# A change to a kernel

A Trainium2 kernel in Tile for eight cores. Each change is traced through the code before it is run; then its result is given, and at the end why.

## The inputs

From the reference program:

~~~python
kernel_name = 'mk_xattn_ffn_d1_seqx_r4_1e96a1'
~~~

The reference program's inputs, by name, type and shape, before any split over the cores:

~~~text
x: bfloat16 [4, 512, 256]
ctx_1024: bfloat16 [4, 512, 256]
L0_xattn_Wq: bfloat16 [256, 256]
L0_xattn_Wk: bfloat16 [256, 256]
L0_xattn_Wv: bfloat16 [256, 256]
L0_ffn_router_w: bfloat16 [256, 64]
L0_ffn_router_b: bfloat16 [64]
L0_ffn_w1: bfloat16 [64, 256, 64]
L0_ffn_b1: bfloat16 [64, 64]
L0_ffn_w2: bfloat16 [64, 64, 256]
L0_ffn_b2: bfloat16 [64, 256]
L0_ffn_sw1: bfloat16 [2, 256, 512]
L0_ffn_sb1: bfloat16 [2, 512]
L0_ffn_sw2: bfloat16 [2, 512, 256]
L0_ffn_sb2: bfloat16 [2, 256]
~~~

## The kernel

This version passes the check below.

~~~python
import numpy as np
import ml_dtypes
import concourse.bass as bass
import concourse.tile as tile
from concourse import mybir
from concourse.masks import make_identity
BF = mybir.dt.bfloat16
F32 = mybir.dt.float32
ALU = mybir.AluOpType
ACTF = mybir.ActivationFunctionType
ET = mybir.EngineType
GROUPS = [list(range(8))]
def input_shard_spec():
    return {
        "x": (("core_a", "core_b"), "hbm", None),
        "ctx_1024": (("core_a", "core_b"), None, None),
    }
def _tables():
    i = np.arange(128)
    vec = (2.0 * i + 0.4 * 256) / (1.4 * 256)
    freq = 1.0 / 10000.0 ** (i / 128.0)
    gamma = 0.96875
    def cs(pos, sign):
        amp = gamma ** (sign * pos)[:, None] * vec[None, :] ** (sign * pos / 512.0)[:, None]
        ang = pos[:, None] * freq[None, :]
        return amp * np.cos(ang), amp * np.sin(ang)
    pos = np.arange(256.0)
    cq, sq = cs(pos, 1.0)
    ck, sk = cs(pos, -1.0)
    ca, sa = cs(pos - 256.0, -1.0)
    base = np.concatenate([ck.T, sk.T, cq.T, sq.T], axis=1)
    nat = lambda a: a.reshape(2, 128, 128).transpose(1, 0, 2).reshape(128, 256)
    far = np.concatenate([nat(ca), nat(sa), nat(-sa)], axis=1)
    far = np.stack([np.zeros_like(far), far])
    bf = ml_dtypes.bfloat16
    return base.astype(bf), far.astype(bf)
def kernel(tc, ins, outs):
    nc = tc.nc
    out = outs[0]
    base_np, far_np = _tables()
    base_d = nc.inline_tensor(base_np, name="cbase")
    far_d = nc.inline_tensor(far_np, name="cfar")
    x, ctx = ins["x"], ins["ctx_1024"]
    V, S, G, PE = nc.vector, nc.scalar, nc.gpsimd, nc.tensor
    from contextlib import ExitStack
    with ExitStack() as es:
        sb = es.enter_context(tc.sbuf_pool(name="sb", bufs=1))
        pp = es.enter_context(tc.tile_pool(name="pp", bufs=8, space=bass.MemoryType.PSUM))
        def T(shape, dt, name):
            return sb.tile(shape, dt, name=name)
        def P(shape, dt, name):
            return pp.tile(shape, dt, name=name, tag="ps")
        ctxA = T([128, 2, 256], BF, "ctxA")
        ctxB = T([128, 2, 256], BF, "ctxB")
        wk = T([128, 2, 256], BF, "wk")
        wq = T([128, 2, 256], BF, "wq")
        wv = T([128, 2, 257], BF, "wv")
        xt = T([128, 2, 256], BF, "xt")
        tab = T([128, 4, 256], BF, "tab")
        far = T([128, 3, 256], BF, "far")
        rw = T([128, 2, 64], BF, "rw")
        rb = T([1, 64], BF, "rb")
        b1 = T([128, 2, 16], BF, "b1")
        sb1 = T([128, 8], BF, "sb1")
        b2 = T([128, 2, 256], BF, "b2")
        sb2 = T([2, 256], BF, "sb2")
        sw1 = T([128, 2, 2, 512], BF, "sw1")
        sw2 = T([128, 8, 256], BF, "sw2")
        w1 = [T([128, 2, 32, 64], BF, f"w1{g}") for g in range(2)]
        w2 = [T([128, 16, 256], BF, f"w2{g}") for g in range(2)]
        tokv = lambda a: a.rearrange("(t p) d -> p t d", p=128)
        sp = nc.sync
        with tc.manual_schedule(engines={ET.SP}):
            sp.dma_start(out=ctxA[:], in_=tokv(ctx[0, 0:256, :]))
            sp.dma_start(out=wk[:], in_=tokv(ins["L0_xattn_Wk"][:, :]))
            half = sp.snap(sp.partition_id() % 2)
            sp.dma_start(out=ctxB[:], in_=tokv(ctx[0, bass.ds(half * 256, 256), :]))
            sp.dma_start(out=far[:].rearrange("p a b -> p (a b)"),
                         in_=far_d[bass.ds(half, 1), :, :].rearrange("a p c -> (a p) c"))
            sp.dma_start(out=wv[:, :, 0:256], in_=tokv(ins["L0_xattn_Wv"][:, :]))
            for s in range(2):
                sp.dma_start(out=sw1[:, :, s], in_=ins["L0_ffn_sw1"][s].rearrange("(p k) h -> p k h", p=128))
            sp.dma_start(out=rw[:], in_=ins["L0_ffn_router_w"].rearrange("(p k) e -> p k e", p=128))
            sp.dma_start(out=rb[:], in_=ins["L0_ffn_router_b"].rearrange("(a e) -> a e", a=1))
            sp.dma_start(out=sb1[:], in_=ins["L0_ffn_sb1"].rearrange("s (p j) -> (s p) j", j=8))
            w1v = ins["L0_ffn_w1"].rearrange("e (p k) h -> p k e h", p=128)
            b1v = ins["L0_ffn_b1"].rearrange("e (s j) -> (e s) j", j=16)
            w2v = ins["L0_ffn_w2"].rearrange("e (s j) d -> (e s) j d", j=16)
            b2v = ins["L0_ffn_b2"]
            for c in range(2):
                sp.dma_start(out=w1[0][:, c], in_=w1v[:, c, 0:32])
            for g in range(2):
                sp.dma_start(out=b1[:, g], in_=b1v[g * 128:(g + 1) * 128])
            sp.dma_start(out=sw2[:], in_=ins["L0_ffn_sw2"].rearrange("s (p j) d -> (s p) j d", j=8))
            sp.dma_start(out=sb2[:], in_=ins["L0_ffn_sb2"][:, :])
            sp.dma_start(out=w2[0][:], in_=w2v[0:128])
            for g in range(2):
                sp.dma_start(out=b2[:, g], in_=b2v[g * 32:(g + 1) * 32, :].unsqueeze(1).to_broadcast([32, 4, 256]))
            for c in range(2):
                sp.dma_start(out=w1[1][:, c], in_=w1v[:, c, 32:64])
            sp.dma_start(out=w2[1][:], in_=w2v[128:256])
        ident = T([128, 128], BF, "ident")
        make_identity(nc, ident[:])
        tri = T([128, 128], BF, "tri")
        G.memset(tri[:], 1.0)
        G.affine_select(out=tri[:], in_=tri[:], compare_op=ALU.is_ge, fill=0.0, base=0, pattern=[[1, 128]],
                        channel_multiplier=-1)
        with tc.manual_schedule(engines={ET.PE, ET.Activation, ET.DVE}):
            S.dma_start(out=xt[:], in_=tokv(x[0]))
            S.dma_start(out=wq[:], in_=tokv(ins["L0_xattn_Wq"][:, :]))
            S.dma_start(out=tab[:].rearrange("p a n -> p (a n)"), in_=base_d[:, :])
            avg = T([128, 128], BF, "avg")
            V.memset(avg[:], 1.0 / 256)
            ones = T([2, 128], BF, "ones")
            V.memset(ones[:], 1.0)
            eps = T([128, 1], F32, "eps")
            V.memset(eps[:], 1e-5)
            scr = T([128, 1], F32, "scr")
            S.activation(scr[:], eps[:], ACTF.Sqrt)
            def transposed(src, name):
                ps = P([128, 2, 256], BF, "ps_" + name)
                for t in range(2):
                    for c in range(2):
                        PE.transpose(ps[:, c, t * 128:(t + 1) * 128], src(t, c), ident[:])
                return ps
            def flat(t):
                return lambda a, c: t[:, a, c * 128:(c + 1) * 128]
            psCA = transposed(flat(ctxA), "ca")
            psX = transposed(flat(xt), "x")
            ctxAT = T([128, 2, 256], BF, "ctxAT")
            xT = T([128, 2, 256], BF, "xT")
            ctxBT = T([128, 2, 256], BF, "ctxBT")
            V.tensor_copy(ctxAT[:], psCA[:])
            V.tensor_copy(xT[:], psX[:])
            psA = P([128, 2, 256], F32, "psA")
            for t in range(2):
                for c in range(2):
                    PE.matmul(psA[:, t], lhsT=ctxAT[:, c, t * 128:(t + 1) * 128], rhs=wk[:, c], start=(c == 0), stop=(c == 1))
            psCB = transposed(flat(ctxB), "cb")
            kAs = T([128, 2, 2, 128], BF, "kAs")
            S.copy(kAs[:].rearrange("p e t i -> p t i e"), psA[:].rearrange("p t (i e) -> p t i e", e=2))
            V.tensor_copy(ctxBT[:], psCB[:])
            psM = P([128, 256], F32, "psM")
            for c in range(2):
                PE.matmul(psM[:], lhsT=avg[:], rhs=wq[:, c], start=(c == 0), stop=(c == 1))
            wqc = T([128, 2, 256], BF, "wqc")
            V.tensor_tensor(wqc[:], wq[:], psM[:].unsqueeze(1).to_broadcast([128, 2, 256]), ALU.subtract)
            def project(w, srcT, name):
                ps = P([128, 2, 256], F32, "ps_" + name)
                for eo in range(2):
                    for c in range(2):
                        PE.matmul(ps[:, eo], lhsT=w[:, c, eo::2], rhs=srcT[:, c], start=(c == 0), stop=(c == 1))
                o = T([128, 2, 256], BF, name + "s")
                S.copy(o[:], ps[:])
                return o
            def rotate(o, tb, name):
                t1 = T([128, 2, 256], BF, name + "t1")
                t2 = T([128, 2, 256], BF, name + "t2")
                r = T([128, 2, 256], BF, name + "r")
                V.tensor_tensor(t1[:], o[:], tab[:, tb:tb + 1].to_broadcast([128, 2, 256]), ALU.mult)
                V.tensor_tensor(t2[:], o[:], tab[:, tb + 1:tb + 2].to_broadcast([128, 2, 256]), ALU.mult)
                V.tensor_tensor(r[:, 0], t1[:, 0], t2[:, 1], ALU.subtract)
                V.tensor_tensor(r[:, 1], t1[:, 1], t2[:, 0], ALU.add)
                return r
            kBs = project(wk, ctxBT, "kB")
            a1 = T([128, 2, 2, 128], BF, "a1")
            a2 = T([128, 2, 2, 128], BF, "a2")
            fl = lambda t: t[:].rearrange("p e t i -> p e (t i)")
            V.tensor_tensor(fl(a1), fl(kAs), far[:, 0:1].to_broadcast([128, 2, 256]), ALU.mult)
            V.tensor_tensor(fl(a2), fl(kAs), far[:, 1:3], ALU.mult)
            qs = project(wqc, xT, "q")
            psTT = [P([128, 256], F32, f"psTT{cb}") for cb in range(2)]
            for cb in range(2):
                cs = slice(cb * 128, (cb + 1) * 128)
                for t in range(2):
                    PE.matmul(psTT[cb][:].rearrange("p (e i) -> p e i", e=2), lhsT=ctxA[:, t, cs], rhs=a1[:, :, t], start=(t == 0), stop=False)
                for t in range(2):
                    PE.matmul(psTT[cb][:, 0:128], lhsT=ctxA[:, t, cs], rhs=a2[:, 1, t], start=False, stop=False)
                    PE.matmul(psTT[cb][:, 128:256], lhsT=ctxA[:, t, cs], rhs=a2[:, 0, t], start=False, stop=(t == 1))
            TT = T([128, 2, 256], BF, "TT")
            for cb in range(2):
                S.copy(TT[:, cb], psTT[cb][:])
            kBr = rotate(kBs, 0, "kB")
            wvm = T([128, 2], F32, "wvm")
            V.tensor_reduce(wvm[:], wv[:, :, 0:256], mybir.AxisListType.X, ALU.add)
            V.tensor_scalar(wv[:, :, 256], wvm[:], 1.0 / 256, None, ALU.mult)
            psV = [P([128, 257], F32, f"psV{t}") for t in range(2)]
            for t in range(2):
                for c in range(2):
                    PE.matmul(psV[t][:], lhsT=ctxBT[:, c, t * 128:(t + 1) * 128], rhs=wv[:, c], start=(c == 0), stop=(c == 1))
            Vs = T([128, 2, 257], BF, "Vs")
            qr = rotate(qs, 2, "q")
            psTV = [P([128, 257], F32, f"psTV{eo}") for eo in range(2)]
            TV = T([128, 2, 257], BF, "TV")
            for eo in range(2):
                for cb in range(2):
                    PE.matmul(psTV[eo][:], lhsT=TT[:, cb, eo * 128:(eo + 1) * 128], rhs=wv[:, cb], start=(cb == 0), stop=(cb == 1))
            for t in range(2):
                S.copy(Vs[:, t], psV[t][:])
            for eo in range(2):
                S.copy(TV[:, eo], psTV[eo][:])
            psS = [P([128, 256], F32, "psS0"), P([128, 128], F32, "psS1")]
            for kt in range(2):
                for eo in range(2):
                    PE.matmul(psS[kt][:], lhsT=kBr[:, eo, kt * 128:(kt + 1) * 128], rhs=qr[:, eo, kt * 128:],
                              start=(eo == 0), stop=(eo == 1))
            sc = [T([128, 256], BF, "sc0"), T([128, 128], BF, "sc1")]
            V.tensor_tensor(sc[0][:, 0:128], psS[0][:, 0:128], tri[:], ALU.mult)
            V.tensor_tensor(sc[1][:], psS[1][:], tri[:], ALU.mult)
            S.copy(sc[0][:, 128:], psS[0][:, 128:])
            st = T([128, 2, 6], F32, "st")
            mv = T([128, 2, 2], F32, "mv")
            sd = T([128, 2], F32, "sd")
            rs1 = T([128, 2], F32, "rs1")
            nrs1 = T([128, 2], F32, "nrs1")
            nmx = T([128, 2], F32, "nmx")
            for t in range(2):
                V.bn_stats(st[:, t], xt[:, t])
            for t in range(2):
                V.bn_aggr(mv[:, t], st[:, t])
            S.activation(sd[:], mv[:, :, 1], ACTF.Sqrt, bias=eps[:])
            V.reciprocal(rs1[:], sd[:])
            V.tensor_scalar(nrs1[:], rs1[:], -1.0, None, ALU.mult)
            V.tensor_scalar(nmx[:], mv[:, :, 0], -1.0, None, ALU.mult)
            x1 = [T([128, 256], F32, f"x1{t}") for t in range(2)]
            hn = [T([128, 256], BF, f"hn{t}") for t in range(2)]
            nm = [T([128, 1], F32, f"nm{t}") for t in range(2)]
            ss = [T([128, 1], F32, f"ss{t}") for t in range(2)]
            s2 = [T([128, 1], F32, f"s2{t}") for t in range(2)]
            r2 = [T([128, 1], F32, f"r2{t}") for t in range(2)]
            sq = T([128, 256], F32, "sq")
            psO = [P([128, 257], F32, f"psO{t}") for t in range(2)]
            for t in range(2):
                ts = slice(t * 128, (t + 1) * 128)
                PE.matmul(psO[t][:], lhsT=sc[0][:, ts], rhs=Vs[:, 0], start=True, stop=False)
                if t == 1:
                    PE.matmul(psO[t][:], lhsT=sc[1][:], rhs=Vs[:, 1], start=False, stop=False)
                for eo in range(2):
                    PE.matmul(psO[t][:], lhsT=qr[:, eo, ts], rhs=TV[:, eo], start=False, stop=(eo == 1))
            for t in range(2):
                V.tensor_scalar(nm[t][:], psO[t][:, 256:257], nrs1[:, t:t + 1], nmx[:, t:t + 1], ALU.mult, ALU.add)
                V.scalar_tensor_tensor(x1[t][:], psO[t][:, 0:256], rs1[:, t:t + 1], xt[:, t], ALU.mult, ALU.add)
                S.activation(sq[:], x1[t][:], ACTF.Square, bias=nm[t][:], accum_out=ss[t][:])
                S.activation(s2[t][:], ss[t][:], ACTF.Sqrt, scale=1.0 / 256, bias=eps[:])
            psH = P([128, 2, 256], BF, "psHT")
            for t in range(2):
                V.reciprocal(r2[t][:], s2[t][:])
                V.tensor_scalar(hn[t][:], x1[t][:], nm[t][:], r2[t][:], ALU.add, ALU.mult)
                for c in range(2):
                    PE.transpose(psH[:, c, t * 128:(t + 1) * 128], hn[t][:, c::2], ident[:])
            S.activation(scr[:], eps[:], ACTF.Silu)
            hT = T([128, 2, 256], BF, "hT")
            V.tensor_copy(hT[:], psH[:])
            psR = P([128, 2, 64], F32, "psR")
            for t in range(2):
                PE.matmul(psR[:, t], lhsT=ones[0:1, :], rhs=rb[:], start=True, stop=False)
                for c in range(2):
                    PE.matmul(psR[:, t], lhsT=hT[:, c, t * 128:(t + 1) * 128], rhs=rw[:, c], start=False, stop=(c == 1))
            m8 = T([128, 2, 8], F32, "m8")
            hm = T([128, 2], F32, "hm")
            th = T([128, 2, 64], F32, "th")
            den = T([128, 2, 64], F32, "den")
            ex = T([128, 2, 64], F32, "ex")
            em = T([128, 2, 64], F32, "em")
            ssum = T([128, 2], F32, "ssum")
            rsum = T([128, 2], F32, "rsum")
            b1f = T([128, 40], F32, "b1f")
            V.tensor_copy(b1f[:, 0:8], sb1[:])
            V.tensor_copy(b1f[:, 8:40], b1[:].rearrange("p g j -> p (g j)"))
            for t in range(2):
                V.max(m8[:, t], psR[:, t])
            V.tensor_scalar(hm[:], m8[:, :, 0], -0.5, None, ALU.mult)
            for t in range(2):
                S.activation(th[:, t], psR[:, t], ACTF.Tanh, bias=hm[:, t:t + 1], scale=0.5)
            V.tensor_scalar(den[:], th[:], -1.0, 1.0, ALU.mult, ALU.add)
            V.reciprocal(den[:], den[:])
            V.scalar_tensor_tensor(ex[:], th[:], 1.0, den[:], ALU.add, ALU.mult)
            for t in range(2):
                V.scalar_tensor_tensor(em[:, t], psR[:, t], m8[:, t, 7:8], ex[:, t], ALU.is_ge, ALU.mult,
                                       accum_out=ssum[:, t:t + 1])
            V.reciprocal(rsum[:], ssum[:])
            cwr = [T([128, 64, 4], BF, f"cwr{t}") for t in range(2)]
            for t in range(2):
                V.tensor_scalar(cwr[t][:], em[:, t].unsqueeze(2).to_broadcast([128, 64, 4]), rsum[:, t:t + 1], None, ALU.mult)
            gate = T([128, 2, 256], BF, "gate")
            acc = [P([128, 256], F32, f"acc{t}") for t in range(2)]
            act = [T([128, 2, 256], BF, f"act{p}") for p in range(20)]
            actg = [None] * 4 + [T([128, 2, 256], BF, f"actg{p}") for p in range(4, 20)]
            sw1f = sw1[:].rearrange("p k s (m j) -> p k (s m) j", j=8)
            w1f = [w[:].rearrange("p k e (s j) -> p k (e s) j", j=16) for w in w1]
            def up(pair):
                ps = P([128, 2, 256], F32, "psE")
                for i in range(2):
                    ch = 2 * pair + i
                    r = ch - 8
                    for c in range(2):
                        lhs = sw1f[:, c, :, ch] if ch < 8 else w1f[r // 16][:, c, :, r % 16]
                        PE.matmul(ps[:, i], lhsT=lhs, rhs=hT[:, c], start=(c == 0), stop=(c == 1))
                for i in range(2):
                    S.activation(act[pair][:, i], ps[:, i], ACTF.Silu, bias=b1f[:, 2 * pair + i:2 * pair + i + 1])
            def gating(pair):
                g = (2 * pair - 8) // 16
                V.tensor_tensor(actg[pair][:], act[pair][:], gate[:, g:g + 1].to_broadcast([128, 2, 256]), ALU.mult)
            first = [True, True]
            def down(t, pair):
                ts = slice(t * 128, (t + 1) * 128)
                for i in range(2):
                    ch = 2 * pair + i
                    r = ch - 8
                    a = act[pair] if ch < 8 else actg[pair]
                    w = sw2[:, ch] if ch < 8 else w2[r // 16][:, r % 16]
                    PE.matmul(acc[t][:], lhsT=a[:, i, ts], rhs=w, start=first[t], stop=False)
                    first[t] = False
            def gates():
                psG = P([128, 2, 256], BF, "psG")
                for g in range(2):
                    for t in range(2):
                        PE.transpose(psG[:, g, t * 128:(t + 1) * 128],
                                     cwr[t][:, 32 * g:32 * g + 32].rearrange("p a b -> p (a b)"), ident[:])
                V.tensor_copy(gate[:], psG[:])
                V.tensor_scalar(b2[:], b2[:], 0.25, None, ALU.mult)
            for p in range(4):
                up(p)
            up(4); down(0, 0); down(1, 0); up(5); down(0, 1); down(1, 1)
            gates()
            gating(4)
            up(6); down(0, 2); down(1, 2)
            gating(5)
            up(7); down(0, 3); down(1, 3)
            gating(6)
            nxt0, nxt1 = 4, 4
            for p in range(8, 20):
                up(p)
                gating(p - 1)
                down(0, nxt0); nxt0 += 1
                if p < 15:
                    down(1, nxt1); nxt1 += 1
            gating(19)
            fin = T([128, 2, 256], BF, "fin")
            every = [T([128, 8, 256], BF, f"every{t}") for t in range(2)]
            outv = out[:, :, :].flatten().rearrange("(r t p d) -> t p r d", r=8, t=2, p=128)
            def finish(t):
                PE.matmul(acc[t][:], lhsT=ones[:], rhs=sb2[:], start=False, stop=False)
                for g in range(2):
                    PE.matmul(acc[t][:], lhsT=gate[:, g, t * 128:(t + 1) * 128], rhs=b2[:, g], start=False, stop=(g == 1))
                V.tensor_tensor(fin[:, t], acc[t][:], x1[t][:], ALU.add)
            with tc.collective(replica_groups=GROUPS, shared_outs=[e[:] for e in every], sems=2) as cc:
                for t in range(2):
                    while t == 0 and nxt0 < 20:
                        down(0, nxt0); nxt0 += 1
                    while t == 1 and nxt1 < 20:
                        down(1, nxt1); nxt1 += 1
                    finish(t)
                    inc = cc.remote_dma_broadcast_einops(every[t][:], fin[:, t], remote_sem=cc.sems[t], repeat="R p f -> S p R f")
                for t in range(2):
                    cc.wait_inc(cc.sems[t], inc, acquire=[every[t][:]])
            for t in range(2):
                nc.sync.dma_start(out=outv[t], in_=every[t][:])
~~~

## The check

Each version is built for the chip and then run in the instruction-level simulator with its race detector on. The run must end, and the outputs must be finite and agree with the reference within bounds. A version can fail by a data race, a semaphore race, a deadlock, NaN or inf, wrong values, a read of memory that it has not written, or a refusal by the build. The simulator fills memory that was never written with NaN and refuses most reads of bytes that still belong to an earlier tile. Tile gives a tile its slot at its first write; tiles of one tag take their slots in the order in which the code first writes them, while other ready work may be reordered; a deadlock over slots is found when the kernel is built. The race detector takes semaphore waits and drains, with what follows from them, as order. Queue order serves between TensorE's matmuls and transposes, except in the row-tile case below; on another engine it does not order a compute instruction's write after an earlier compute instruction's read, whatever the distance. It also counts as data races, when nothing orders them, two engines on one PSUM bank and 32-partition quadrant, reads included; two matmuls from different row tiles of one tiling mode into one bank and quadrant; and two Pool instructions in which different Q7 cores both read or both write the same 16 partitions, the cores being counted from each operand's start partition. A wait on an engine's compute instruction covers its earlier compute instructions. Most reads of SBUF or PSUM bytes last written under another tensor's name are refused, padding included.

## Change 1, to the kernel above

~~~diff
--- before.py
+++ after.py
@@ -9,6 +9,9 @@
 ALU = mybir.AluOpType
 ACTF = mybir.ActivationFunctionType
 ET = mybir.EngineType
+WARM0 = [512] * 6
+WARM1 = [512] * 6
+WARM2 = [128]
 GROUPS = [list(range(8))]
 def input_shard_spec():
     return {
@@ -45,7 +48,8 @@
     from contextlib import ExitStack
     with ExitStack() as es:
         sb = es.enter_context(tc.sbuf_pool(name="sb", bufs=1))
-        pp = es.enter_context(tc.tile_pool(name="pp", bufs=8, space=bass.MemoryType.PSUM))
+        pp = es.enter_context(tc.tile_pool(name="pp", bufs=7, space=bass.MemoryType.PSUM))
+        pw = es.enter_context(tc.tile_pool(name="pw", bufs=1, space=bass.MemoryType.PSUM))
         def T(shape, dt, name):
             return sb.tile(shape, dt, name=name)
         def P(shape, dt, name):
@@ -54,9 +58,9 @@
         ctxB = T([128, 2, 256], BF, "ctxB")
         wk = T([128, 2, 256], BF, "wk")
         wq = T([128, 2, 256], BF, "wq")
-        wv = T([128, 2, 257], BF, "wv")
+        wv = T([128, 2, 256], BF, "wv")
         xt = T([128, 2, 256], BF, "xt")
-        tab = T([128, 4, 256], BF, "tab")
+        tab = T([128, 5, 256], BF, "tab")
         far = T([128, 3, 256], BF, "far")
         rw = T([128, 2, 64], BF, "rw")
         rb = T([1, 64], BF, "rb")
@@ -72,12 +76,11 @@
         sp = nc.sync
         with tc.manual_schedule(engines={ET.SP}):
             sp.dma_start(out=ctxA[:], in_=tokv(ctx[0, 0:256, :]))
-            sp.dma_start(out=wk[:], in_=tokv(ins["L0_xattn_Wk"][:, :]))
             half = sp.snap(sp.partition_id() % 2)
             sp.dma_start(out=ctxB[:], in_=tokv(ctx[0, bass.ds(half * 256, 256), :]))
             sp.dma_start(out=far[:].rearrange("p a b -> p (a b)"),
                          in_=far_d[bass.ds(half, 1), :, :].rearrange("a p c -> (a p) c"))
-            sp.dma_start(out=wv[:, :, 0:256], in_=tokv(ins["L0_xattn_Wv"][:, :]))
+            sp.dma_start(out=wv[:], in_=tokv(ins["L0_xattn_Wv"][:, :]))
             for s in range(2):
                 sp.dma_start(out=sw1[:, :, s], in_=ins["L0_ffn_sw1"][s].rearrange("(p k) h -> p k h", p=128))
             sp.dma_start(out=rw[:], in_=ins["L0_ffn_router_w"].rearrange("(p k) e -> p k e", p=128))
@@ -92,31 +95,41 @@
             for g in range(2):
                 sp.dma_start(out=b1[:, g], in_=b1v[g * 128:(g + 1) * 128])
             sp.dma_start(out=sw2[:], in_=ins["L0_ffn_sw2"].rearrange("s (p j) d -> (s p) j d", j=8))
+            sp.dma_start(out=w2[0][:], in_=w2v[0:128])
             sp.dma_start(out=sb2[:], in_=ins["L0_ffn_sb2"][:, :])
-            sp.dma_start(out=w2[0][:], in_=w2v[0:128])
             for g in range(2):
                 sp.dma_start(out=b2[:, g], in_=b2v[g * 32:(g + 1) * 32, :].unsqueeze(1).to_broadcast([32, 4, 256]))
             for c in range(2):
                 sp.dma_start(out=w1[1][:, c], in_=w1v[:, c, 32:64])
             sp.dma_start(out=w2[1][:], in_=w2v[128:256])
+        wz = T([128, 512], BF, "wz")
+        G.memset(wz[:], 0.0)
         ident = T([128, 128], BF, "ident")
         make_identity(nc, ident[:])
+        cen = T([128, 2, 128], BF, "cen")
+        G.memset(cen[:, 1], -1.0 / 256)
+        G.tensor_tensor(cen[:, 0], ident[:], cen[:, 1], ALU.add)
         tri = T([128, 128], BF, "tri")
         G.memset(tri[:], 1.0)
         G.affine_select(out=tri[:], in_=tri[:], compare_op=ALU.is_ge, fill=0.0, base=0, pattern=[[1, 128]],
                         channel_multiplier=-1)
         with tc.manual_schedule(engines={ET.PE, ET.Activation, ET.DVE}):
             S.dma_start(out=xt[:], in_=tokv(x[0]))
+            S.dma_start(out=wk[:], in_=tokv(ins["L0_xattn_Wk"][:, :]))
             S.dma_start(out=wq[:], in_=tokv(ins["L0_xattn_Wq"][:, :]))
-            S.dma_start(out=tab[:].rearrange("p a n -> p (a n)"), in_=base_d[:, :])
-            avg = T([128, 128], BF, "avg")
-            V.memset(avg[:], 1.0 / 256)
+            S.dma_start(out=tab[:, 0:2].rearrange("p a n -> p (a n)"), in_=base_d[:, 0:512])
+            S.dma_start(out=tab[:, 2:4].rearrange("p a n -> p (a n)"), in_=base_d[:, 512:1024])
+            G.tensor_scalar(tab[:, 4], tab[:, 3], -1.0, None, ALU.mult)
             ones = T([2, 128], BF, "ones")
             V.memset(ones[:], 1.0)
             eps = T([128, 1], F32, "eps")
             V.memset(eps[:], 1e-5)
             scr = T([128, 1], F32, "scr")
             S.activation(scr[:], eps[:], ACTF.Sqrt)
+            psW = pw.tile([128, 512], F32, name="psW")
+            def warm(*ns):
+                for n in ns:
+                    PE.matmul(psW[:, 0:n], lhsT=wz[:, 0:128], rhs=wz[:, 0:n], start=True, stop=True)
             def transposed(src, name):
                 ps = P([128, 2, 256], BF, "ps_" + name)
                 for t in range(2):
@@ -125,26 +138,36 @@
                 return ps
             def flat(t):
                 return lambda a, c: t[:, a, c * 128:(c + 1) * 128]
-            psCA = transposed(flat(ctxA), "ca")
-            psX = transposed(flat(xt), "x")
             ctxAT = T([128, 2, 256], BF, "ctxAT")
             xT = T([128, 2, 256], BF, "xT")
             ctxBT = T([128, 2, 256], BF, "ctxBT")
+            warm(*WARM0)
+            psCA = transposed(flat(ctxA), "ca")
             V.tensor_copy(ctxAT[:], psCA[:])
+            psX = transposed(flat(xt), "x")
             V.tensor_copy(xT[:], psX[:])
             psA = P([128, 2, 256], F32, "psA")
             for t in range(2):
                 for c in range(2):
                     PE.matmul(psA[:, t], lhsT=ctxAT[:, c, t * 128:(t + 1) * 128], rhs=wk[:, c], start=(c == 0), stop=(c == 1))
-            psCB = transposed(flat(ctxB), "cb")
             kAs = T([128, 2, 2, 128], BF, "kAs")
             S.copy(kAs[:].rearrange("p e t i -> p t i e"), psA[:].rearrange("p t (i e) -> p t i e", e=2))
+            st = T([128, 2, 6], F32, "st")
+            mv = T([128, 2, 2], F32, "mv")
+            sd = T([128, 2], F32, "sd")
+            rs1 = T([128, 2], F32, "rs1")
+            for t in range(2):
+                V.bn_stats(st[:, t], xt[:, t])
+            for t in range(2):
+                V.bn_aggr(mv[:, t], st[:, t])
+            psM = P([128, 2, 256], F32, "psM")
+            for co in range(2):
+                for ci in range(2):
+                    PE.matmul(psM[:, co], lhsT=cen[:, 0 if ci == co else 1], rhs=wq[:, ci], start=(ci == 0), stop=(ci == 1))
+            wqc = T([128, 2, 256], BF, "wqc")
+            S.copy(wqc[:], psM[:])
+            psCB = transposed(flat(ctxB), "cb")
             V.tensor_copy(ctxBT[:], psCB[:])
-            psM = P([128, 256], F32, "psM")
-            for c in range(2):
-                PE.matmul(psM[:], lhsT=avg[:], rhs=wq[:, c], start=(c == 0), stop=(c == 1))
-            wqc = T([128, 2, 256], BF, "wqc")
-            V.tensor_tensor(wqc[:], wq[:], psM[:].unsqueeze(1).to_broadcast([128, 2, 256]), ALU.subtract)
             def project(w, srcT, name):
                 ps = P([128, 2, 256], F32, "ps_" + name)
                 for eo in range(2):
@@ -153,15 +176,6 @@
                 o = T([128, 2, 256], BF, name + "s")
                 S.copy(o[:], ps[:])
                 return o
-            def rotate(o, tb, name):
-                t1 = T([128, 2, 256], BF, name + "t1")
-                t2 = T([128, 2, 256], BF, name + "t2")
-                r = T([128, 2, 256], BF, name + "r")
-                V.tensor_tensor(t1[:], o[:], tab[:, tb:tb + 1].to_broadcast([128, 2, 256]), ALU.mult)
-                V.tensor_tensor(t2[:], o[:], tab[:, tb + 1:tb + 2].to_broadcast([128, 2, 256]), ALU.mult)
-                V.tensor_tensor(r[:, 0], t1[:, 0], t2[:, 1], ALU.subtract)
-                V.tensor_tensor(r[:, 1], t1[:, 1], t2[:, 0], ALU.add)
-                return r
             kBs = project(wk, ctxBT, "kB")
             a1 = T([128, 2, 2, 128], BF, "a1")
             a2 = T([128, 2, 2, 128], BF, "a2")
@@ -169,88 +183,87 @@
             V.tensor_tensor(fl(a1), fl(kAs), far[:, 0:1].to_broadcast([128, 2, 256]), ALU.mult)
             V.tensor_tensor(fl(a2), fl(kAs), far[:, 1:3], ALU.mult)
             qs = project(wqc, xT, "q")
-            psTT = [P([128, 256], F32, f"psTT{cb}") for cb in range(2)]
+            psTT = P([128, 2, 256], F32, "psTT")
             for cb in range(2):
                 cs = slice(cb * 128, (cb + 1) * 128)
                 for t in range(2):
-                    PE.matmul(psTT[cb][:].rearrange("p (e i) -> p e i", e=2), lhsT=ctxA[:, t, cs], rhs=a1[:, :, t], start=(t == 0), stop=False)
-                for t in range(2):
-                    PE.matmul(psTT[cb][:, 0:128], lhsT=ctxA[:, t, cs], rhs=a2[:, 1, t], start=False, stop=False)
-                    PE.matmul(psTT[cb][:, 128:256], lhsT=ctxA[:, t, cs], rhs=a2[:, 0, t], start=False, stop=(t == 1))
+                    PE.matmul(psTT[:, cb].rearrange("p (e i) -> p e i", e=2), lhsT=ctxA[:, t, cs], rhs=a1[:, :, t], start=(t == 0), stop=False)
+                for t in range(2):
+                    PE.matmul(psTT[:, cb, 0:128], lhsT=ctxA[:, t, cs], rhs=a2[:, 1, t], start=False, stop=False)
+                    PE.matmul(psTT[:, cb, 128:256], lhsT=ctxA[:, t, cs], rhs=a2[:, 0, t], start=False, stop=(t == 1))
             TT = T([128, 2, 256], BF, "TT")
-            for cb in range(2):
-                S.copy(TT[:, cb], psTT[cb][:])
-            kBr = rotate(kBs, 0, "kB")
-            wvm = T([128, 2], F32, "wvm")
-            V.tensor_reduce(wvm[:], wv[:, :, 0:256], mybir.AxisListType.X, ALU.add)
-            V.tensor_scalar(wv[:, :, 256], wvm[:], 1.0 / 256, None, ALU.mult)
-            psV = [P([128, 257], F32, f"psV{t}") for t in range(2)]
+            S.copy(TT[:], psTT[:])
+            kBt1 = T([128, 2, 256], BF, "kBt1")
+            kBt2 = T([128, 2, 256], BF, "kBt2")
+            kBr = T([128, 2, 256], BF, "kBr")
+            V.tensor_tensor(kBt1[:], kBs[:], tab[:, 0:1].to_broadcast([128, 2, 256]), ALU.mult)
+            V.tensor_tensor(kBt2[:], kBs[:], tab[:, 1:2].to_broadcast([128, 2, 256]), ALU.mult)
+            V.tensor_tensor(kBr[:, 0], kBt1[:, 0], kBt2[:, 1], ALU.subtract)
+            V.tensor_tensor(kBr[:, 1], kBt1[:, 1], kBt2[:, 0], ALU.add)
+            q1 = T([128, 2, 256], BF, "q1")
+            q2 = T([128, 2, 256], BF, "q2")
+            V.tensor_tensor(q1[:], qs[:], tab[:, 2:3].to_broadcast([128, 2, 256]), ALU.mult)
+            V.tensor_tensor(q2[:], qs[:], tab[:, 3:5], ALU.mult)
+            psV = P([128, 2, 256], F32, "psV")
             for t in range(2):
                 for c in range(2):
-                    PE.matmul(psV[t][:], lhsT=ctxBT[:, c, t * 128:(t + 1) * 128], rhs=wv[:, c], start=(c == 0), stop=(c == 1))
-            Vs = T([128, 2, 257], BF, "Vs")
-            qr = rotate(qs, 2, "q")
-            psTV = [P([128, 257], F32, f"psTV{eo}") for eo in range(2)]
-            TV = T([128, 2, 257], BF, "TV")
+                    PE.matmul(psV[:, t], lhsT=ctxBT[:, c, t * 128:(t + 1) * 128], rhs=wv[:, c], start=(c == 0), stop=(c == 1))
+            Vs = T([128, 2, 256], BF, "Vs")
+            S.copy(Vs[:], psV[:])
+            psTV = P([128, 2, 256], F32, "psTV")
+            TV = T([128, 2, 256], BF, "TV")
             for eo in range(2):
                 for cb in range(2):
-                    PE.matmul(psTV[eo][:], lhsT=TT[:, cb, eo * 128:(eo + 1) * 128], rhs=wv[:, cb], start=(cb == 0), stop=(cb == 1))
-            for t in range(2):
-                S.copy(Vs[:, t], psV[t][:])
-            for eo in range(2):
-                S.copy(TV[:, eo], psTV[eo][:])
+                    PE.matmul(psTV[:, eo], lhsT=TT[:, cb, eo * 128:(eo + 1) * 128], rhs=wv[:, cb], start=(cb == 0), stop=(cb == 1))
+            S.copy(TV[:], psTV[:])
+            S.activation(sd[:], mv[:, :, 1], ACTF.Sqrt, bias=eps[:])
             psS = [P([128, 256], F32, "psS0"), P([128, 128], F32, "psS1")]
+            qterms = [(0, q1, 0), (1, q1, 1), (0, q2, 1), (1, q2, 0)]
             for kt in range(2):
-                for eo in range(2):
-                    PE.matmul(psS[kt][:], lhsT=kBr[:, eo, kt * 128:(kt + 1) * 128], rhs=qr[:, eo, kt * 128:],
-                              start=(eo == 0), stop=(eo == 1))
+                for n, (eo, qq, h) in enumerate(qterms):
+                    PE.matmul(psS[kt][:], lhsT=kBr[:, eo, kt * 128:(kt + 1) * 128], rhs=qq[:, h, kt * 128:],
+                              start=(n == 0), stop=(n == 3))
             sc = [T([128, 256], BF, "sc0"), T([128, 128], BF, "sc1")]
             V.tensor_tensor(sc[0][:, 0:128], psS[0][:, 0:128], tri[:], ALU.mult)
             V.tensor_tensor(sc[1][:], psS[1][:], tri[:], ALU.mult)
             S.copy(sc[0][:, 128:], psS[0][:, 128:])
-            st = T([128, 2, 6], F32, "st")
-            mv = T([128, 2, 2], F32, "mv")
-            sd = T([128, 2], F32, "sd")
-            rs1 = T([128, 2], F32, "rs1")
-            nrs1 = T([128, 2], F32, "nrs1")
-            nmx = T([128, 2], F32, "nmx")
-            for t in range(2):
-                V.bn_stats(st[:, t], xt[:, t])
-            for t in range(2):
-                V.bn_aggr(mv[:, t], st[:, t])
-            S.activation(sd[:], mv[:, :, 1], ACTF.Sqrt, bias=eps[:])
             V.reciprocal(rs1[:], sd[:])
-            V.tensor_scalar(nrs1[:], rs1[:], -1.0, None, ALU.mult)
-            V.tensor_scalar(nmx[:], mv[:, :, 0], -1.0, None, ALU.mult)
             x1 = [T([128, 256], F32, f"x1{t}") for t in range(2)]
             hn = [T([128, 256], BF, f"hn{t}") for t in range(2)]
+            sm = [T([128, 1], F32, f"sm{t}") for t in range(2)]
             nm = [T([128, 1], F32, f"nm{t}") for t in range(2)]
             ss = [T([128, 1], F32, f"ss{t}") for t in range(2)]
             s2 = [T([128, 1], F32, f"s2{t}") for t in range(2)]
             r2 = [T([128, 1], F32, f"r2{t}") for t in range(2)]
             sq = T([128, 256], F32, "sq")
-            psO = [P([128, 257], F32, f"psO{t}") for t in range(2)]
+            psO = [P([128, 256], F32, f"psO{t}") for t in range(2)]
             for t in range(2):
                 ts = slice(t * 128, (t + 1) * 128)
-                PE.matmul(psO[t][:], lhsT=sc[0][:, ts], rhs=Vs[:, 0], start=True, stop=False)
+                for n, (eo, qq, h) in enumerate(qterms):
+                    PE.matmul(psO[t][:], lhsT=qq[:, h, ts], rhs=TV[:, eo], start=(n == 0), stop=False)
+            for t in range(2):
+                ts = slice(t * 128, (t + 1) * 128)
+                PE.matmul(psO[t][:], lhsT=sc[0][:, ts], rhs=Vs[:, 0], start=False, stop=(t == 0))
                 if t == 1:
-                    PE.matmul(psO[t][:], lhsT=sc[1][:], rhs=Vs[:, 1], start=False, stop=False)
-                for eo in range(2):
-                    PE.matmul(psO[t][:], lhsT=qr[:, eo, ts], rhs=TV[:, eo], start=False, stop=(eo == 1))
-            for t in range(2):
-                V.tensor_scalar(nm[t][:], psO[t][:, 256:257], nrs1[:, t:t + 1], nmx[:, t:t + 1], ALU.mult, ALU.add)
-                V.scalar_tensor_tensor(x1[t][:], psO[t][:, 0:256], rs1[:, t:t + 1], xt[:, t], ALU.mult, ALU.add)
+                    PE.matmul(psO[t][:], lhsT=sc[1][:], rhs=Vs[:, 1], start=False, stop=True)
+            for t in range(2):
+                V.scalar_tensor_tensor(x1[t][:], psO[t][:], rs1[:, t:t + 1], xt[:, t], ALU.mult, ALU.add, accum_out=sm[t][:])
+                V.tensor_scalar(nm[t][:], sm[t][:], -1.0 / 256, None, ALU.mult)
                 S.activation(sq[:], x1[t][:], ACTF.Square, bias=nm[t][:], accum_out=ss[t][:])
                 S.activation(s2[t][:], ss[t][:], ACTF.Sqrt, scale=1.0 / 256, bias=eps[:])
-            psH = P([128, 2, 256], BF, "psHT")
+            warm(*WARM1)
+            hT = T([128, 2, 256], BF, "hT")
             for t in range(2):
                 V.reciprocal(r2[t][:], s2[t][:])
                 V.tensor_scalar(hn[t][:], x1[t][:], nm[t][:], r2[t][:], ALU.add, ALU.mult)
+            for t in range(2):
+                psH = P([128, 2, 128], BF, f"psH{t}")
                 for c in range(2):
-                    PE.transpose(psH[:, c, t * 128:(t + 1) * 128], hn[t][:, c::2], ident[:])
+                    PE.transpose(psH[:, c], hn[t][:, c::2], ident[:])
+                V.tensor_copy(hT[:, :, t * 128:(t + 1) * 128], psH[:])
+                if t == 0:
+                    warm(*WARM2)
             S.activation(scr[:], eps[:], ACTF.Silu)
-            hT = T([128, 2, 256], BF, "hT")
-            V.tensor_copy(hT[:], psH[:])
             psR = P([128, 2, 64], F32, "psR")
             for t in range(2):
                 PE.matmul(psR[:, t], lhsT=ones[0:1, :], rhs=rb[:], start=True, stop=False)
~~~

### Trace

1. The diff, hunk by hunk.
 - Constants: WARM0 and WARM1 are six 512s each, WARM2 is one 128.
 - Pools: `pp` drops from 8 to 7 buffers; `pw` has 1 PSUM buffer.
 - `wv` shrinks to 256 columns; `tab` grows to 5 rows.
 - SP queue: `wk` leaves, `wv[:]` loads whole, `sb2` and `w2[0]` swap.
 - Pool: new `wz`, new `cen`, a negated row `tab[:, 4]`. `wk` and a split `tab` load move to the Activation queue. `avg` goes.
 - `warm` writes `psW`. Transposes, bn_stats and `psCB` are reordered; `psM` becomes [128,2,256].
 - `rotate` is removed; `q1`/`q2` and `qterms` replace `qr`. `psTT`, `psV`, `psTV` become one tile each.
 - `psO` narrows to 256; row sums come from `accum_out=sm`. `psH` becomes two tiles.

2. PSUM total. 7 + 1 = 8 banks, the whole of the eight per partition. The largest tiles, [128,2,256] F32, take 2 × 256 × 4 = 2048 bytes, one bank. `psW` at 512 F32 is also 2048. No tile spills.

3. Does losing one slot of tag "ps" close a cycle? First writes run: psCA, psX, psA, psM, psCB, ps_kB, ps_q (seven), psTT (8th), psV, psTV, psS0, psS1, psO0, psO1, psH0, psH1, psR, five psE, acc0, acc1, then psE and psG.
 - The 8th needs one of the first seven; psCA is freed by `V.tensor_copy(ctxAT[:], psCA[:])`, which depends on nothing later on PE.
 - psO0 (13th) and psO1 can use slots of psCB, kB or q, whose copies on V and S precede.
 - In the steady loop acc0 and acc1 stay live, leaving five slots; each psE is freed by its two Silu activations on S, which wait only on its own matmuls and on `b1f`.
 - psR is freed by the `em` instructions on V, which need S's Tanh, issued before any Silu of `up`.
 Every reader depends on earlier PE work, and the tiles that must be live together fit in the seven slots, so the slots keep moving.

4. Can the new manual orders of PE, Activation and DVE wait on each other? PE: warm, psCA, psX, psA, psM, psCB, kB, q, TT, V, TV, S. S: the DMAs, kAs, wqc, kBs, qs, TT, Vs, TV, sd, sc. V: ctxAT, xT, bn, ctxBT, a1, a2, kBr, q1, q2, sc.
 - psM needs `cen` and `wq`; `wqc` on S follows kAs. `project(wqc, ...)` needs wqc and xT, both earlier.
 - psTT needs a1 and a2, which follow ctxBT on V; ctxBT needs psCB, before TT on PE.
 - psS needs kBr, q1 and q2, which need kBs, qs and `tab`.
 - `sd` needs `mv`, already on V before ctxBT, and `eps`.
 All edges point backward in code.

5. Is `wk` read before it is written? It is loaded by `S.dma_start(out=wk[:], ...)` ahead of psA's matmuls, and Tile adds the data wait. `wv` is wholly written by one DMA and no column 256 is read now. The swapped SP loads are independent of each other.

6. `tab[:, 4]`: no DMA writes it. `G.tensor_scalar(tab[:, 4], tab[:, 3], -1.0, None, ALU.mult)` is traced after the second table DMA and before `V.tensor_tensor(q2[:], qs[:], tab[:, 3:5], ALU.mult)`. Pool is outside this manual set, but the read-after-write is tracked on both sides. Operands are SBUF, so Pool may run it.

7. `cen`: memset of row 1 to -1/256, then row 0 = ident + row 1. 255/256 and 1/256 are exact in bf16. The Trainium skill's GPSIMD page says consecutive Pool instructions are no barrier between Q7 cores; here every operand starts at partition 0 on 128 partitions, so each core reads only what it wrote, and Tile waits as well.
 Value: psM[:, 0] = wq0 minus 1/256 of the column sums of wq0 and wq1; psM[:, 1] likewise. This equals the former subtraction of the average.

8. Do two groups in one bank destroy each other? The Trainium skill's PSUM page says a `first_mm` clears written-bits over the whole bank, leaving data. In psTT, cb=0 runs all six matmuls before cb=1 starts; the start at t=0 writes all 256 columns of its half through `(e i)`, so later narrow adds find set bits. The clear at cb=1 reaches a finished group only. psM, psV and psTV run each half to its end in the same way. The psO0 group is left open while psO1 starts, but those are separate tiles in separate banks.

9. Rotation signs. Old: qr0 = q0·cq − q1·sq, qr1 = q1·cq + q0·sq. Table rows 2, 3, 4 are cq, sq, −sq. q1 holds (q0·cq, q1·cq); q2 holds (q0·sq, −q1·sq). Terms: (0,q1,0) and (0,q2,1) give k0·qr0; (1,q1,1) and (1,q2,0) give k1·qr1. The same four terms serve TV. For kt=1, `qq[:, h, 128:]` has 128 columns, matching psS1. start at n=0 and stop at n=3 are right for psS; in psO stop comes at sc[0] for t=0 and sc[1] for t=1.

10. Row mean. Formerly nm came from column 256 of psO. Now sm must be the sum over 256 columns of x1. Would the accumulator use op1 rather than sum? The existing `em` line has op1 mult and feeds the softmax normaliser through `accum_out=ssum`, so it sums; with op1 add it is a sum here too. Both are fp32, so no low-precision accumulation. nm = −sm/256 is minus the mean, as Square and hn expect. The instruction has one PSUM tensor, psO, and xt from SBUF.

11. psH split: psH0 takes both transposes of t=0 at 128 columns each; the copy writes `hT[:, :, 0:128]`, then psH1 writes 128:256. All 256 read columns per tile are written; the outputs are bf16 like hn. `warm(*WARM2)` between them touches only psW.

12. Warm-up: `wz` is wholly memset on Pool before the reads; the fifteen or fewer (13) matmuls write psW with start and stop and nobody reads it. Two TensorE writes with full 128 rows are one row tile, ordered by the queue. No engine shares that bank.

13. Removed names: `avg`, `nrs1`, `nmx`, `qr`, `wvm` have no remaining reader; `st`, `mv`, `sd` and `rs1` are merely moved ahead of use. SBUF growth is a few KiB at most.

14. Weighing: no slot cycle, no unwritten read, and the algebra matches. The riskiest new access is q2's read of `tab[:, 4]`, closed by the Pool write traced before it. The slot cut is next, closed by the early readers. The forecast is a pass.

Verdict before the run: it passes the check (chance of passing: 88 in 100).

### Result

The version passed the check.

## Why change 1 passed

A near version read memory that it had not written, or went out of bounds:

~~~text
concourse.bass_interp.WorkerFailure: Worker process crashed during simulation: 1 (exit code 1), 2 (exit code 1), 3 (exit code 1), 4 (exit code 1), 5 (exit code 1), 6 (exit code 1), 7 (exit code 1), 8 (exit code 1)
Worker 1 raised RuntimeError: Attempt to read data for sbuf tensor tab_109 (id: 12) accessed memory that's uninitialized
(The other workers' errors are in this exception's `raised`, and on stderr.)
~~~

From that version to this one:

~~~diff
--- before.py
+++ after.py
@@ -114,5 +114,4 @@
         G.affine_select(out=tri[:], in_=tri[:], compare_op=ALU.is_ge, fill=0.0, base=0, pattern=[[1, 128]],
                         channel_multiplier=-1)
-        G.tensor_scalar(tab[:, 4], tab[:, 3], -1.0, None, ALU.mult)
         with tc.manual_schedule(engines={ET.PE, ET.Activation, ET.DVE}):
             S.dma_start(out=xt[:], in_=tokv(x[0]))
@@ -121,4 +120,5 @@
             S.dma_start(out=tab[:, 0:2].rearrange("p a n -> p (a n)"), in_=base_d[:, 0:512])
             S.dma_start(out=tab[:, 2:4].rearrange("p a n -> p (a n)"), in_=base_d[:, 512:1024])
+            G.tensor_scalar(tab[:, 4], tab[:, 3], -1.0, None, ALU.mult)
             ones = T([2, 128], BF, "ones")
             V.memset(ones[:], 1.0)
~~~

The place that could most easily have broken is the fifth table row. `tab` grows to `[128, 5, 256]`, but the DMAs fill only `tab[:, 0:2]` and `tab[:, 2:4]`. Row 4 comes solely from `G.tensor_scalar(tab[:, 4], tab[:, 3], -1.0, None, ALU.mult)`, which reads row 3.

Tile derives a read-after-write wait from the order in which the code issues accesses. In this version the Pool line follows `S.dma_start(out=tab[:, 2:4]...)`, so the negation waits for that DMA, and `V.tensor_tensor(q2[:], qs[:], tab[:, 3:5], ALU.mult)` waits for the negation.

The near version issues the same Pool line before the `manual_schedule` block of PE, Activation and DVE, hence before any write to `tab`. No earlier writer exists to wait for, and its run stopped with "Attempt to read data for sbuf tensor tab_109 ... accessed memory that's uninitialized". The message names only the tensor, but the moved line is the only difference and every other read of `tab` follows its writers in the code, so the refused read is this line's read of `tab[:, 3]`.

The slot cut to 7 + 1 PSUM banks holds because each "ps" tile but psO0, acc0 and acc1 is freed by a copy or reader that waits for no later PE work, and with acc0 and acc1 live five slots are left. The statistics hold because `accum_out=sm[t][:]` sums the 256 columns of `x1`.

The trace in hindsight. The forecast was right. Step 6 decided it: it names the second table DMA, then the Pool negation, then the read by `q2`, which is exactly the order the near version lacks.

Step 1 is false in one clause: the `tab` load does not move to the Activation queue. It was already issued there, as `S.dma_start(out=tab[:]...)`, and is only split in two; of the two loads only `wk` moves. Nothing later in the trace rests on that clause.

The order of first writes in step 3 holds. `acc` is a list built before `up` is called, but Tile assigns a slot at first write: psE for pairs 0 to 4 come first, then acc0 and acc1 by `down(0, 0); down(1, 0)`.

The pass settles the slot doubt of step 3, the `accum_out` sum of step 10 and the signs of step 9 in the simulator.

To carry over. When a tile gains a region computed on chip from another region of it, check that the computing line is issued after the DMA that fills its source and before the first reader; in straight code Tile makes a read wait for its data only on writers already traced.
